# A change to a kernel

A Trainium2 kernel in Tile for eight cores. Each change is traced through the code before it is run; then its result is given, and at the end why.

## The inputs

From the reference program:

~~~python
kernel_name = 'mk_macaron_d1_jaxref_r4_12f82f'
_drawn_inputs = setup_float32
def setup_float32(seed: int=0):
    np.random.seed(seed)
    _w = jnp.asarray
    def _L0_attn_setup():
        import jax, jax.numpy as jnp
        import numpy as np
        import math
        B, T, E, H = (4, 512, 256, 16)
        D = E // H
        rng = jax.random.key(0)
        k1, k2, k3, k4, k5 = jax.random.split(rng, 5)
        scale_w = 1.0 / math.sqrt(E)
        return {'query': jax.random.normal(k1, (B, T, E), jnp.float32), 'key': jax.random.normal(k2, (B, T, E), jnp.float32), 'value': jax.random.normal(k3, (B, T, E), jnp.float32), 'in_proj_weight': jax.random.normal(k4, (3 * E, E), jnp.float32) * scale_w, 'out_proj_weight': jax.random.normal(k5, (E, E), jnp.float32) * scale_w}
    _L0_attn_in = _L0_attn_setup()
    def _L0_ffn_setup():
        import jax, jax.numpy as jnp
        import numpy as np
        E = 8
        K = 2
        D = 256
        B, N = (4, 1024)
        DC = 128
        key = jax.random.key(0)
        ks = jax.random.split(key, 6)
        x = jax.random.normal(ks[0], (B, N, D), jnp.float32)
        cond = jax.random.normal(ks[1], (B, N, DC), jnp.float32)
        mask = jnp.ones((B, N), jnp.float32)
        W_shared = jax.random.normal(ks[2], (D, D), jnp.float32) * 0.02
        W_expert = jax.random.normal(ks[3], (D, D), jnp.float32) * 0.02
        W_gate = jax.random.normal(ks[4], (D, E - 1), jnp.float32) * 0.02
        bias = jnp.zeros((D,), jnp.float32)
        return dict(x=x, cond=cond, mask=mask, W_shared=W_shared, W_expert=W_expert, W_gate=W_gate, bias=bias)
    _L0_ffn_in = _L0_ffn_setup()
    _d = {'L0_attn_query': _L0_attn_in['query'], 'L0_attn_key': _L0_attn_in['key'], 'L0_attn_value': _L0_attn_in['value'], 'L0_attn_in_proj_weight': _L0_attn_in['in_proj_weight'], 'L0_attn_out_proj_weight': _L0_attn_in['out_proj_weight'], 'L0_ffn_cond': _L0_ffn_in['cond'], 'L0_ffn_mask': _L0_ffn_in['mask'], 'L0_ffn_W_shared': _L0_ffn_in['W_shared'], 'L0_ffn_W_expert': _L0_ffn_in['W_expert'], 'L0_ffn_W_gate': _L0_ffn_in['W_gate'], 'L0_ffn_bias': _L0_ffn_in['bias']}
    _x0 = _d['L0_attn_query']
    _d['L0_attn_query'] = jax.random.normal(jax.random.fold_in(jax.random.key(0), 1), (8, 1024, 256), dtype=_x0.dtype)
    del _x0
    return _d
def setup_float32(seed=0):
    import zlib
    import numpy as np
    out = dict(_drawn_inputs(seed))
    spreads = {'L0_ffn_bias': (0.0, 0.1)}
    factors = {}
    for name, (base, spread) in spreads.items():
        noise = np.random.default_rng([zlib.crc32(name.encode()), seed]).standard_normal(out[name].shape)
        drawn = base * np.exp(spread * noise) if base else spread * noise
        out[name] = jnp.asarray(drawn.astype(out[name].dtype))
    for name, factor in factors.items():
        out[name] = (out[name] * factor).astype(out[name].dtype)
    return out
def setup_inputs():
    return {k: jnp.asarray(v).astype(jnp.bfloat16) for k, v in setup_float32(0).items()}
~~~

## The kernel

This version passes the check below.

~~~python
from concourse import mybir
import concourse.bass as bass
F32 = mybir.dt.float32
BF = mybir.dt.bfloat16
I32 = mybir.dt.int32
U16 = mybir.dt.uint16
ALU = mybir.AluOpType
ACTF = mybir.ActivationFunctionType
AX = mybir.AxisListType
LIMIT = 64.0
EPS = 1e-5
NT = 8
H = 16
VW = 17
LEAD = 2
CHECK_AFTER = 3
def input_shard_spec():
    return {"L0_attn_query": (("core_a", "core_b", "hbm"), None, None)}
def kernel(tc, ins, outs):
    nc = tc.nc
    x_in = ins["L0_attn_query"]
    out = outs[0]
    with (
        tc.sbuf_pool(name="const", bufs=1) as cp,
        tc.sbuf_pool(name="work", bufs=3) as wp,
        tc.sbuf_pool(name="probs", bufs=4) as pp,
        tc.psum_pool(name="ps_s", bufs=2) as ps_s,
        tc.psum_pool(name="ps_o", bufs=2) as ps_o,
        tc.psum_pool(name="ps_m", bufs=2) as ps_m,
    ):
        x_sb = cp.tile([128, NT, 256], BF, name="x_sb")
        xv = x_in[0].rearrange("(t p) e -> p t e", p=128)
        wse = cp.tile([128, 2, 2, 256], BF, name="wse")
        win = cp.tile([128, 6, 256], BF, name="win")
        wout = cp.tile([128, 2, 256], BF, name="wout")
        hb = cp.tile([128, 256], BF, name="hb")
        nc.sync.dma_start(out=wse[:, 0], in_=ins["L0_ffn_W_shared"].rearrange("(c p) e -> p c e", p=128))
        nc.scalar.dma_start(out=wse[:, 1], in_=ins["L0_ffn_W_expert"].rearrange("(c p) e -> p c e", p=128))
        nc.sync.dma_start(out=x_sb[:, 0:1, :], in_=xv[:, 0:1, :])
        nc.scalar.dma_start(out=win[:, 0:4], in_=ins["L0_attn_in_proj_weight"][0:512, :].rearrange("(c p) e -> p c e", p=128))
        nc.sync.dma_start(out=hb[:], in_=ins["L0_ffn_bias"].rearrange("(o e) -> o e", o=1).to_broadcast([128, 256]))
        nc.sync.dma_start(out=x_sb[:, 1:2, :], in_=xv[:, 1:2, :])
        nc.scalar.dma_start(out=win[:, 4:6], in_=ins["L0_attn_in_proj_weight"][512:768, :].rearrange("(c p) e -> p c e", p=128))
        nc.sync.dma_start(out=x_sb[:, 2:4, :], in_=xv[:, 2:4, :])
        nc.sync.dma_start(out=x_sb[:, 4:8, :], in_=xv[:, 4:8, :])
        nc.sync.dma_start(out=wout[:], in_=ins["L0_attn_out_proj_weight"].rearrange("(c p) e -> p c e", p=128))
        ident = cp.tile([128, 128], BF, name="ident")
        nc.gpsimd.memset(ident[:], 1.0)
        nc.gpsimd.affine_select(out=ident[:], in_=ident[:], pattern=[[-1, 128]], compare_op=ALU.is_equal,
                                fill=0.0, base=0, channel_multiplier=1)
        nhalf = cp.tile([128, 1], F32, name="nhalf")
        nc.gpsimd.memset(nhalf[:], -0.5)
        hmask = cp.tile([128, 8, 128], BF, name="hmask")
        nc.gpsimd.memset(hmask[:], 1.0)
        nc.gpsimd.affine_select(out=hmask[:], in_=hmask[:], pattern=[[-16, 8], [0, 128]], compare_op=ALU.is_ge,
                                fill=0.0, base=0, channel_multiplier=1)
        nc.gpsimd.affine_select(out=hmask[:], in_=hmask[:], pattern=[[16, 8], [0, 128]], compare_op=ALU.is_ge,
                                fill=0.0, base=15, channel_multiplier=-1)
        zeros = cp.tile([128, H * VW], BF, name="zeros")
        nc.gpsimd.memset(zeros[:], 0.0)
        ones = cp.tile([128, 128], F32, name="ones")
        nc.gpsimd.memset(ones[:], 1.0)
        NQ = NT
        qm = [cp.tile([128, 2, 8, 128], BF, name=f"qm{n}") for n in range(NQ)]
        for n in range(2, NQ):
            nc.gpsimd.memset(qm[n][:].bitcast(mybir.dt.uint32), 0)
        qkT = cp.tile([128, 4, NT * 128], BF, name="qkT")
        v_sb = cp.tile([128, NT, H, VW], BF, name="v_sb")
        nc.gpsimd.memset(v_sb[:, :, :, 16:17], 1.0)
        mabs = cp.tile([128, 4, 128], BF, name="mabs")
        hmaskf = cp.tile([128, 8], F32, name="hmaskf")
        nc.gpsimd.tensor_copy(hmaskf[:], hmask[:, :, 0])
        hb2 = cp.tile([128, 256], BF, name="hb2")
        nc.gpsimd.tensor_scalar(out=hb2[:], in0=hb[:], scalar1=0.5, scalar2=None, op0=ALU.mult)
        wcT = cp.tile([128, 2, 256], BF, name="wcT")
        wqkT = cp.tile([128, 2, 512], BF, name="wqkT")
        wvT = cp.tile([128, 2, 256], BF, name="wvT")
        woT = cp.tile([128, 2, 256], BF, name="woT")
        wsum = cp.tile([128, 2, 256], F32, name="wsum")
        wcen = cp.tile([128, 2, 256], BF, name="wcen")
        wmean = cp.tile([128, 2], F32, name="wmean")
        nc.vector.tensor_tensor(out=wsum[:], in0=wse[:, 0], in1=wse[:, 1], op=ALU.add)
        nc.vector.tensor_reduce(out=wmean[:], in_=wsum[:], axis=AX.X, op=ALU.add)
        nc.vector.tensor_scalar(out=wmean[:], in0=wmean[:], scalar1=1.0 / 256, scalar2=None, op0=ALU.mult)
        for fc in range(2):
            nc.vector.tensor_scalar(out=wcen[:, fc], in0=wsum[:, fc], scalar1=wmean[:, fc:fc + 1], scalar2=0.5,
                                    op0=ALU.subtract, op1=ALU.mult)
        def transpose_w(src, fc0):
            p = ps_m.tile([128, 2, 256], BF, name="pwt", tag="m")
            for ec in range(2):
                for fc in range(2):
                    nc.tensor.transpose(p[:, ec, fc * 128:(fc + 1) * 128], src[:, fc0 + fc, ec * 128:(ec + 1) * 128], ident[:])
            return p
        nc.scalar.copy(wcT[:], transpose_w(wcen, 0)[:])
        def load_qkv_weights():
            p = transpose_w(win, 0)
            nc.scalar.mul(wqkT[:, :, 0:256], p[:], 0.25)
            p = transpose_w(win, 2)
            nc.scalar.copy(wqkT[:, :, 256:512], p[:])
            p = transpose_w(win, 4)
            nc.scalar.copy(wvT[:], p[:])
        def load_o_weights():
            p = transpose_w(wout, 0)
            nc.vector.tensor_copy(woT[:], p[:])
        def evac(out_ap, in_ap, eng):
            if eng == "s":
                nc.scalar.copy(out_ap, in_ap)
            else:
                nc.vector.tensor_copy(out_ap, in_ap)
        def stats(src, name):
            st = wp.tile([128, 6], F32, name="st" + name)
            mv = wp.tile([128, 2], F32, name="mv" + name)
            rs = wp.tile([128, 1], F32, name="rs" + name)
            nc.vector.bn_stats(out=st[:], in_=src)
            nc.vector.bn_aggr(out=mv[:], in_=st[:])
            nc.vector.tensor_scalar(out=rs[:], in0=mv[:, 1:2], scalar1=EPS, scalar2=None, op0=ALU.add)
            nc.gpsimd.tensor_tensor(out=rs[:], in0=rs[:], in1=nhalf[:], op=ALU.pow)
            return mv, rs
        def transposed(src, name, eng):
            p = ps_m.tile([128, 2, 128], BF, name="pt" + name, tag="m")
            for ec in range(2):
                nc.tensor.transpose(p[:, ec, :], src[:, ec * 128:(ec + 1) * 128], ident[:])
            xt = wp.tile([128, 2, 128], BF, name="xt" + name)
            evac(xt[:], p[:], eng)
            return xt
        def ffn(src, dst, name, eng):
            _, rs = stats(src, name)
            xt = transposed(src, name, eng)
            xb = wp.tile([128, 256], F32, name="xb" + name)
            nc.gpsimd.tensor_tensor(out=xb[:], in0=src, in1=hb2[:], op=ALU.add)
            p = ps_m.tile([128, 256], F32, name="pf" + name, tag="m")
            for ec in range(2):
                nc.tensor.matmul(p[:], lhsT=xt[:, ec, :], rhs=wcT[:, ec, :], start=(ec == 0), stop=(ec == 1))
            nc.vector.scalar_tensor_tensor(out=dst, in0=p[:], scalar=rs[:], in1=xb[:], op0=ALU.mult, op1=ALU.add)
        x1 = [cp.tile([128, 256], BF, name=f"x1_{t}") for t in range(NT)]
        on = [cp.tile([128, 256], BF, name=f"on_{t}") for t in range(NT)]
        def prologue(t):
            eng = "s" if t < 2 else "v"
            ffn(x_sb[:, t, :], x1[t][:], "a", eng)
            if t == 0:
                load_qkv_weights()
            mv, rs = stats(x1[t][:], "b")
            xn = wp.tile([128, 256], BF, name="xn")
            nc.vector.tensor_scalar(out=xn[:], in0=x1[t][:], scalar1=mv[:, 0:1], scalar2=rs[:], op0=ALU.subtract, op1=ALU.mult)
            xt = transposed(xn, "b", eng)
            sl = slice(t * 128, (t + 1) * 128)
            p = ps_m.tile([128, 4, 128], F32, name="pqk", tag="m")
            for c in range(4):
                for ec in range(2):
                    nc.tensor.matmul(p[:, c, :], lhsT=wqkT[:, ec, c * 128:(c + 1) * 128],
                                     rhs=xt[:, ec, :], start=(ec == 0), stop=(ec == 1), skip_group_check=True)
            nc.vector.tensor_copy(qkT[:, 0:2, sl], p[:, 0:2, :])
            evac(qkT[:, 2:4, sl], p[:, 2:4, :], eng)
            q = qm[t % NQ]
            if t < 2:
                for c in range(2):
                    nc.vector.tensor_tensor(out=q[:, c], in0=qkT[:, c:c + 1, sl].to_broadcast([128, 8, 128]), in1=hmask[:], op=ALU.mult)
            else:
                for s in range(8):
                    nc.sync.dma_start(out=q[16 * s:16 * s + 16, :, s, :], in_=qkT[16 * s:16 * s + 16, 0:2, sl])
            pv = ps_m.tile([128, 256], F32, name="pv", tag="m")
            for ec in range(2):
                nc.tensor.matmul(pv[:], lhsT=xt[:, ec, :], rhs=wvT[:, ec, :], start=(ec == 0), stop=(ec == 1))
            evac(v_sb[:, t, :, 0:16], pv[:].rearrange("p (h d) -> p h d", d=16), eng)
            if t == 0:
                nc.vector.tensor_scalar(out=mabs[:].bitcast(U16), in0=qkT[:, :, sl].bitcast(U16), scalar1=0x7FFF, scalar2=None,
                                        op0=ALU.bitwise_and)
            else:
                ab = wp.tile([128, 4, 128], BF, name="ab")
                nc.vector.tensor_scalar(out=ab[:].bitcast(U16), in0=qkT[:, :, sl].bitcast(U16), scalar1=0x7FFF, scalar2=None,
                                        op0=ALU.bitwise_and)
                nc.vector.tensor_tensor(out=mabs[:], in0=mabs[:], in1=ab[:], op=ALU.max)
        safe = cp.tile([128, 1], I32, name="safe")
        def normalise(o, dst):
            rl = wp.tile([128, H, 1], F32, name="rl")
            nc.vector.reciprocal(rl[:], o[:, :, 16:17])
            nc.vector.tensor_tensor(out=dst.rearrange("p (h d) -> p h d", d=16), in0=o[:, :, 0:16],
                                    in1=rl[:].to_broadcast([128, H, 16]), op=ALU.mult)
        def attention(i):
            o = ps_o.tile([128, H, VW], F32, name="o")
            nc.tensor.matmul(o[:].rearrange("p h d -> p (h d)"), lhsT=ident[:], rhs=zeros[:], start=True, stop=False,
                             skip_group_check=True)
            q = qm[i % NQ]
            js = [i] + list(range(i))
            for n, j in enumerate(js):
                for c in range(2):
                    s = ps_s.tile([128, 8, 128], F32, name="s")
                    for hh in range(2):
                        nc.tensor.matmul(s[:, 4 * hh:4 * hh + 4, :], lhsT=qkT[:, 2 + c, j * 128:(j + 1) * 128],
                                         rhs=q[:, c, 4 * hh:4 * hh + 4, :], start=True, stop=True)
                    pt = pp.tile([128, 8, 128], BF, name="pt")
                    nc.scalar.activation(out=pt[:], in_=s[:], func=ACTF.Exp)
                    if j == i:
                        nc.gpsimd.affine_select(out=pt[:], in_=pt[:], pattern=[[0, 8], [1, 128]], compare_op=ALU.is_ge,
                                                fill=0.0, base=0, channel_multiplier=-1)
                    for h in range(8):
                        nc.tensor.matmul(o[:, c * 8 + h, :], lhsT=pt[:, h, :], rhs=v_sb[:, j, c * 8 + h, :],
                                         start=False, stop=(n == i and c == 1 and h == 7), skip_group_check=True)
            if i <= CHECK_AFTER:
                normalise(o, on[i][:])
            else:
                onf = wp.tile([128, 256], BF, name="onf")
                normalise(o, onf[:])
                nc.vector.copy_predicated(on[i][:], safe[:].to_broadcast([128, 256]), onf[:])
        every = [cp.tile([128, 8, 256], BF, name=f"every{t}") for t in range(NT)]
        mine = [cp.tile([128, 256], BF, name=f"mine{t}") for t in range(NT)]
        def post(i):
            xt = transposed(on[i], "c", "v")
            p = ps_m.tile([128, 256], F32, name="py", tag="m")
            for ec in range(2):
                nc.tensor.matmul(p[:], lhsT=xt[:, ec, :], rhs=woT[:, ec, :], start=(ec == 0), stop=(ec == 1))
            x2 = wp.tile([128, 256], BF, name="x2")
            nc.vector.tensor_tensor(out=x2[:], in0=p[:], in1=x1[i][:], op=ALU.add)
            ffn(x2[:], mine[i][:], "d", "v")
        def bound_check():
            mx = wp.tile([128, 4], F32, name="mx")
            nc.vector.tensor_reduce(out=mx[:], in_=mabs[:], axis=AX.X, op=ALU.max)
            pr = wp.tile([128, 2, 1], F32, name="pr")
            nc.vector.tensor_tensor(out=pr[:, :, 0], in0=mx[:, 0:2], in1=mx[:, 2:4], op=ALU.mult)
            pg = wp.tile([128, 2, 8], F32, name="pg")
            nc.vector.tensor_tensor(out=pg[:], in0=pr[:].to_broadcast([128, 2, 8]),
                                    in1=hmaskf[:].rearrange("p (o g) -> p o g", o=1).to_broadcast([128, 2, 8]), op=ALU.mult)
            pb = ps_m.tile([128, 16], F32, name="pb", tag="m")
            nc.tensor.matmul(pb[:], lhsT=ones[:], rhs=pg[:].rearrange("p c g -> p (c g)"), start=True, stop=True)
            bnd = wp.tile([128, 1], F32, name="bnd")
            nc.vector.tensor_reduce(out=bnd[:], in_=pb[:], axis=AX.X, op=ALU.max)
            nc.vector.tensor_scalar(out=safe[:], in0=bnd[:], scalar1=LIMIT, scalar2=None, op0=ALU.is_le)
        def exact_if_unsafe():
            flag = nc.values_load(safe[0:1, 0:1], min_val=0, max_val=1)
            with tc.If(flag == 0):
                for i in range(NT):
                    exact_attention(i)
        def exact_attention(i):
            q0, w = i * 128, (i + 1) * 128
            o = ps_o.tile([128, H, VW], F32, name="o")
            for h in range(H):
                c, s8 = divmod(h, 8)
                qs = wp.tile([128, 128], BF, name="qs")
                nc.vector.tensor_scalar(out=qs[:], in0=qkT[:, c, q0:q0 + 128], scalar1=hmaskf[:, s8:s8 + 1], scalar2=None, op0=ALU.mult)
                s = ps_s.tile([128, 8, 128], F32, name="s")
                sf = s[:].rearrange("p a b -> p (a b)")
                for k0 in range(0, w, 512):
                    k1 = min(w, k0 + 512)
                    nc.tensor.matmul(sf[:, k0:k1], lhsT=qs[:], rhs=qkT[:, 2 + c, k0:k1], start=True, stop=True)
                sm = wp.tile([128, 1024], F32, name="sm")
                nc.vector.tensor_copy(sm[:, 0:w], sf[:, 0:w])
                nc.gpsimd.affine_select(out=sm[:, q0:w], in_=sm[:, q0:w], pattern=[[-1, 128]], compare_op=ALU.is_ge,
                                        fill=-3.0e38, base=0, channel_multiplier=1)
                m1 = wp.tile([128, 1], F32, name="m1")
                nc.vector.tensor_reduce(out=m1[:], in_=sm[:, 0:w], axis=AX.X, op=ALU.max)
                nc.vector.tensor_scalar(out=m1[:], in0=m1[:], scalar1=-1.0, scalar2=None, op0=ALU.mult)
                pe = wp.tile([128, 1024], BF, name="pe")
                nc.scalar.activation(out=pe[:, 0:w], in_=sm[:, 0:w], func=ACTF.Exp, bias=m1[:])
                pT = ps_m.tile([128, 8, 128], BF, name="pT", tag="m")
                for j in range(i + 1):
                    nc.tensor.transpose(pT[:, j, :], pe[:, j * 128:(j + 1) * 128], ident[:])
                pt = pp.tile([128, 8, 128], BF, name="pt")
                nc.vector.tensor_copy(pt[:, 0:i + 1, :], pT[:, 0:i + 1, :])
                for j in range(i + 1):
                    nc.tensor.matmul(o[:, h, :], lhsT=pt[:, j, :], rhs=v_sb[:, j, h, :], start=(j == 0), stop=(j == i),
                                     skip_group_check=True)
            normalise(o, on[i][:])
        def send(i):
            with tc.collective(replica_groups=[list(range(8))], shared_outs=[every[i][:]], sems=1) as cc:
                (recv,) = cc.sems
                cc.remote_dma_broadcast_einops(every[i][:], mine[i][:], remote_sem=recv, repeat="R p f -> S p R f")
                cc.wait_inc(recv, 16, acquire=[every[i][:]])
            nc.sync.dma_start(out=out[:, i * 128:(i + 1) * 128, :].rearrange("r p f -> p r f"), in_=every[i][:])
        for i in range(CHECK_AFTER + 1, NT):
            nc.gpsimd.memset(on[i][:], 0.0)
        for t in range(LEAD):
            prologue(t)
        done = 0
        for i in range(CHECK_AFTER + 1):
            lead = LEAD + 2 * i
            for t in range(lead, min(NT, lead + 2)):
                prologue(t)
            attention(i)
        load_o_weights()
        bound_check()
        exact_if_unsafe()
        for i in range(CHECK_AFTER + 1):
            post(i)
            send(i)
        for i in range(CHECK_AFTER + 1, NT):
            attention(i)
            post(i)
            send(i)
~~~

## The check

Each version is built for the chip and then run in the instruction-level simulator with its race detector on. The run must end, and the outputs must be finite and agree with the reference within bounds. A version can fail by a data race, a semaphore race, a deadlock, NaN or inf, wrong values, a read of memory that it has not written, or a refusal by the build. The simulator fills memory that was never written with NaN and refuses most reads of bytes that still belong to an earlier tile. Tile gives a tile its slot at its first write; tiles of one tag take their slots in the order in which the code first writes them, while other ready work may be reordered; a deadlock over slots is found when the kernel is built. The race detector takes semaphore waits and drains, with what follows from them, as order. Queue order serves between TensorE's matmuls and transposes, except in the row-tile case below; on another engine it does not order a compute instruction's write after an earlier compute instruction's read, whatever the distance. It also counts as data races, when nothing orders them, two engines on one PSUM bank and 32-partition quadrant, reads included; two matmuls from different row tiles of one tiling mode into one bank and quadrant; and two Pool instructions in which different Q7 cores both read or both write the same 16 partitions, the cores being counted from each operand's start partition. A wait on an engine's compute instruction covers its earlier compute instructions. Most reads of SBUF or PSUM bytes last written under another tensor's name are refused, padding included.

## Change 1, to the kernel above

~~~diff
--- before.py
+++ after.py
@@ -7,13 +7,14 @@
 ALU = mybir.AluOpType
 ACTF = mybir.ActivationFunctionType
 AX = mybir.AxisListType
+PE = mybir.EngineType.PE
 LIMIT = 64.0
+SCALE = 0.25
 EPS = 1e-5
 NT = 8
 H = 16
 VW = 17
-LEAD = 2
-CHECK_AFTER = 3
+CHECK_AFTER = 4
 def input_shard_spec():
     return {"L0_attn_query": (("core_a", "core_b", "hbm"), None, None)}
 def kernel(tc, ins, outs):
@@ -23,145 +24,146 @@
     with (
         tc.sbuf_pool(name="const", bufs=1) as cp,
         tc.sbuf_pool(name="work", bufs=3) as wp,
-        tc.sbuf_pool(name="probs", bufs=4) as pp,
-        tc.psum_pool(name="ps_s", bufs=2) as ps_s,
+        tc.sbuf_pool(name="probs", bufs=6) as pp,
+        tc.psum_pool(name="ps_s", bufs=1) as ps_s,
         tc.psum_pool(name="ps_o", bufs=2) as ps_o,
-        tc.psum_pool(name="ps_m", bufs=2) as ps_m,
+        tc.psum_pool(name="ps_m", bufs=1) as ps_m,
     ):
         x_sb = cp.tile([128, NT, 256], BF, name="x_sb")
         xv = x_in[0].rearrange("(t p) e -> p t e", p=128)
-        wse = cp.tile([128, 2, 2, 256], BF, name="wse")
-        win = cp.tile([128, 6, 256], BF, name="win")
-        wout = cp.tile([128, 2, 256], BF, name="wout")
+        xT = cp.tile([128, 2, NT * 128], BF, name="xT")
+        wsT = cp.tile([128, 2, 256], BF, name="wsT")
+        weT = cp.tile([128, 2, 256], BF, name="weT")
+        wiT = cp.tile([128, 2, 768], BF, name="wiT")
+        woT = cp.tile([128, 2, 256], BF, name="woT")
         hb = cp.tile([128, 256], BF, name="hb")
-        nc.sync.dma_start(out=wse[:, 0], in_=ins["L0_ffn_W_shared"].rearrange("(c p) e -> p c e", p=128))
-        nc.scalar.dma_start(out=wse[:, 1], in_=ins["L0_ffn_W_expert"].rearrange("(c p) e -> p c e", p=128))
-        nc.sync.dma_start(out=x_sb[:, 0:1, :], in_=xv[:, 0:1, :])
-        nc.scalar.dma_start(out=win[:, 0:4], in_=ins["L0_attn_in_proj_weight"][0:512, :].rearrange("(c p) e -> p c e", p=128))
-        nc.sync.dma_start(out=hb[:], in_=ins["L0_ffn_bias"].rearrange("(o e) -> o e", o=1).to_broadcast([128, 256]))
-        nc.sync.dma_start(out=x_sb[:, 1:2, :], in_=xv[:, 1:2, :])
-        nc.scalar.dma_start(out=win[:, 4:6], in_=ins["L0_attn_in_proj_weight"][512:768, :].rearrange("(c p) e -> p c e", p=128))
-        nc.sync.dma_start(out=x_sb[:, 2:4, :], in_=xv[:, 2:4, :])
-        nc.sync.dma_start(out=x_sb[:, 4:8, :], in_=xv[:, 4:8, :])
-        nc.sync.dma_start(out=wout[:], in_=ins["L0_attn_out_proj_weight"].rearrange("(c p) e -> p c e", p=128))
+        nc.sync.dma_start_transpose(out=wsT[:], in_=ins["L0_ffn_W_shared"][:, :])
+        nc.scalar.dma_start(out=x_sb[:, 0:2, :], in_=xv[:, 0:2, :])
+        nc.sync.dma_start_transpose(out=weT[:], in_=ins["L0_ffn_W_expert"][:, :])
+        nc.scalar.dma_start(out=hb[:], in_=ins["L0_ffn_bias"].rearrange("(o e) -> o e", o=1).to_broadcast([128, 256]))
+        nc.sync.dma_start_transpose(out=xT[:, :, 0:256], in_=x_in[0, 0:256, :])
+        nc.scalar.dma_start(out=x_sb[:, 2:8, :], in_=xv[:, 2:8, :])
+        nc.sync.dma_start_transpose(out=wiT[:], in_=ins["L0_attn_in_proj_weight"][:, :])
+        nc.sync.dma_start_transpose(out=xT[:, :, 256:1024], in_=x_in[0, 256:1024, :])
+        nc.sync.dma_start_transpose(out=woT[:], in_=ins["L0_attn_out_proj_weight"][:, :])
+        cofs = cp.tile([128, 128], BF, name="cofs")
+        nc.vector.memset(cofs[:], -1.0 / 256)
         ident = cp.tile([128, 128], BF, name="ident")
-        nc.gpsimd.memset(ident[:], 1.0)
+        nc.vector.memset(ident[:], 1.0)
         nc.gpsimd.affine_select(out=ident[:], in_=ident[:], pattern=[[-1, 128]], compare_op=ALU.is_equal,
                                 fill=0.0, base=0, channel_multiplier=1)
+        cdia = cp.tile([128, 128], BF, name="cdia")
+        nc.vector.tensor_tensor(out=cdia[:], in0=ident[:], in1=cofs[:], op=ALU.add)
         nhalf = cp.tile([128, 1], F32, name="nhalf")
-        nc.gpsimd.memset(nhalf[:], -0.5)
-        hmask = cp.tile([128, 8, 128], BF, name="hmask")
-        nc.gpsimd.memset(hmask[:], 1.0)
-        nc.gpsimd.affine_select(out=hmask[:], in_=hmask[:], pattern=[[-16, 8], [0, 128]], compare_op=ALU.is_ge,
+        nc.vector.memset(nhalf[:], -0.5)
+        hmask = cp.tile([128, 8], F32, name="hmask")
+        nc.vector.memset(hmask[:], 1.0)
+        nc.gpsimd.affine_select(out=hmask[:], in_=hmask[:], pattern=[[-16, 8]], compare_op=ALU.is_ge,
                                 fill=0.0, base=0, channel_multiplier=1)
-        nc.gpsimd.affine_select(out=hmask[:], in_=hmask[:], pattern=[[16, 8], [0, 128]], compare_op=ALU.is_ge,
+        nc.gpsimd.affine_select(out=hmask[:], in_=hmask[:], pattern=[[16, 8]], compare_op=ALU.is_ge,
                                 fill=0.0, base=15, channel_multiplier=-1)
-        zeros = cp.tile([128, H * VW], BF, name="zeros")
-        nc.gpsimd.memset(zeros[:], 0.0)
+        parm = cp.tile([128, 2], F32, name="parm")
+        nc.vector.tensor_reduce(out=parm[:], in_=hmask[:].rearrange("p (g r) -> p r g", r=2), axis=AX.X, op=ALU.add)
         ones = cp.tile([128, 128], F32, name="ones")
-        nc.gpsimd.memset(ones[:], 1.0)
-        NQ = NT
-        qm = [cp.tile([128, 2, 8, 128], BF, name=f"qm{n}") for n in range(NQ)]
-        for n in range(2, NQ):
-            nc.gpsimd.memset(qm[n][:].bitcast(mybir.dt.uint32), 0)
+        hb2 = cp.tile([128, 256], BF, name="hb2")
+        nc.vector.tensor_scalar(out=hb2[:], in0=hb[:], scalar1=0.5, scalar2=None, op0=ALU.mult)
         qkT = cp.tile([128, 4, NT * 128], BF, name="qkT")
+        qm = cp.tile([128, 2, 2, NT * 128], BF, name="qm")
         v_sb = cp.tile([128, NT, H, VW], BF, name="v_sb")
-        nc.gpsimd.memset(v_sb[:, :, :, 16:17], 1.0)
         mabs = cp.tile([128, 4, 128], BF, name="mabs")
-        hmaskf = cp.tile([128, 8], F32, name="hmaskf")
-        nc.gpsimd.tensor_copy(hmaskf[:], hmask[:, :, 0])
-        hb2 = cp.tile([128, 256], BF, name="hb2")
-        nc.gpsimd.tensor_scalar(out=hb2[:], in0=hb[:], scalar1=0.5, scalar2=None, op0=ALU.mult)
         wcT = cp.tile([128, 2, 256], BF, name="wcT")
-        wqkT = cp.tile([128, 2, 512], BF, name="wqkT")
-        wvT = cp.tile([128, 2, 256], BF, name="wvT")
-        woT = cp.tile([128, 2, 256], BF, name="woT")
-        wsum = cp.tile([128, 2, 256], F32, name="wsum")
-        wcen = cp.tile([128, 2, 256], BF, name="wcen")
-        wmean = cp.tile([128, 2], F32, name="wmean")
-        nc.vector.tensor_tensor(out=wsum[:], in0=wse[:, 0], in1=wse[:, 1], op=ALU.add)
-        nc.vector.tensor_reduce(out=wmean[:], in_=wsum[:], axis=AX.X, op=ALU.add)
-        nc.vector.tensor_scalar(out=wmean[:], in0=wmean[:], scalar1=1.0 / 256, scalar2=None, op0=ALU.mult)
-        for fc in range(2):
-            nc.vector.tensor_scalar(out=wcen[:, fc], in0=wsum[:, fc], scalar1=wmean[:, fc:fc + 1], scalar2=0.5,
-                                    op0=ALU.subtract, op1=ALU.mult)
-        def transpose_w(src, fc0):
-            p = ps_m.tile([128, 2, 256], BF, name="pwt", tag="m")
-            for ec in range(2):
-                for fc in range(2):
-                    nc.tensor.transpose(p[:, ec, fc * 128:(fc + 1) * 128], src[:, fc0 + fc, ec * 128:(ec + 1) * 128], ident[:])
-            return p
-        nc.scalar.copy(wcT[:], transpose_w(wcen, 0)[:])
-        def load_qkv_weights():
-            p = transpose_w(win, 0)
-            nc.scalar.mul(wqkT[:, :, 0:256], p[:], 0.25)
-            p = transpose_w(win, 2)
-            nc.scalar.copy(wqkT[:, :, 256:512], p[:])
-            p = transpose_w(win, 4)
-            nc.scalar.copy(wvT[:], p[:])
-        def load_o_weights():
-            p = transpose_w(wout, 0)
-            nc.vector.tensor_copy(woT[:], p[:])
+        s4 = ps_s.tile([128, 4, 2, 256], F32, name="s4")
+        banks = [ps_m.tile([128, 2, 256], F32, name=f"bank{b}") for b in range(2)]
+        turn = [0]
+        def scratch(dims, dtype):
+            k = turn[0] = turn[0] + 1
+            ap = banks[k % 2][:, k // 2 % 2, :]
+            if dtype == BF:
+                ap = ap.bitcast(BF)
+            ap = ap[:, 0:dims[0] * (dims[1] if len(dims) > 1 else 1)]
+            return ap.rearrange("p (a b) -> p a b", a=dims[0]) if len(dims) > 1 else ap
         def evac(out_ap, in_ap, eng):
             if eng == "s":
                 nc.scalar.copy(out_ap, in_ap)
             else:
                 nc.vector.tensor_copy(out_ap, in_ap)
-        def stats(src, name):
-            st = wp.tile([128, 6], F32, name="st" + name)
-            mv = wp.tile([128, 2], F32, name="mv" + name)
-            rs = wp.tile([128, 1], F32, name="rs" + name)
+        def stats(src, name, bufs=None, half=False):
+            st = wp.tile([128, 6], F32, name="st" + name, bufs=bufs)
+            mv = wp.tile([128, 2], F32, name="mv" + name, bufs=bufs)
+            rs = wp.tile([128, 1], F32, name="rs" + name, bufs=bufs)
             nc.vector.bn_stats(out=st[:], in_=src)
             nc.vector.bn_aggr(out=mv[:], in_=st[:])
-            nc.vector.tensor_scalar(out=rs[:], in0=mv[:, 1:2], scalar1=EPS, scalar2=None, op0=ALU.add)
+            nc.vector.tensor_scalar(out=rs[:], in0=mv[:, 1:2], scalar1=EPS, scalar2=4.0 if half else 1.0, op0=ALU.add, op1=ALU.mult)
             nc.gpsimd.tensor_tensor(out=rs[:], in0=rs[:], in1=nhalf[:], op=ALU.pow)
             return mv, rs
         def transposed(src, name, eng):
-            p = ps_m.tile([128, 2, 128], BF, name="pt" + name, tag="m")
+            p = scratch((2, 128), BF)
             for ec in range(2):
                 nc.tensor.transpose(p[:, ec, :], src[:, ec * 128:(ec + 1) * 128], ident[:])
             xt = wp.tile([128, 2, 128], BF, name="xt" + name)
-            evac(xt[:], p[:], eng)
+            evac(xt[:], p, eng)
             return xt
-        def ffn(src, dst, name, eng):
-            _, rs = stats(src, name)
-            xt = transposed(src, name, eng)
-            xb = wp.tile([128, 256], F32, name="xb" + name)
+        def residual(src, name, bufs=None):
+            xb = wp.tile([128, 256], F32, name="xb" + name, bufs=bufs)
             nc.gpsimd.tensor_tensor(out=xb[:], in0=src, in1=hb2[:], op=ALU.add)
-            p = ps_m.tile([128, 256], F32, name="pf" + name, tag="m")
-            for ec in range(2):
-                nc.tensor.matmul(p[:], lhsT=xt[:, ec, :], rhs=wcT[:, ec, :], start=(ec == 0), stop=(ec == 1))
-            nc.vector.scalar_tensor_tensor(out=dst, in0=p[:], scalar=rs[:], in1=xb[:], op0=ALU.mult, op1=ALU.add)
+            return xb
+        def ffn_mm(lhs, rs, xb, dst, name):
+            p = scratch((256,), F32)
+            for ec in range(2):
+                nc.tensor.matmul(p, lhsT=lhs(ec), rhs=wcT[:, ec, :], start=(ec == 0), stop=(ec == 1))
+            nc.vector.scalar_tensor_tensor(out=dst, in0=p, scalar=rs[:], in1=xb[:], op0=ALU.mult, op1=ALU.add)
         x1 = [cp.tile([128, 256], BF, name=f"x1_{t}") for t in range(NT)]
         on = [cp.tile([128, 256], BF, name=f"on_{t}") for t in range(NT)]
-        def prologue(t):
-            eng = "s" if t < 2 else "v"
-            ffn(x_sb[:, t, :], x1[t][:], "a", eng)
-            if t == 0:
-                load_qkv_weights()
+        live = {}
+        def centre(w, first):
+            if first:
+                live["pc"] = [scratch((256,), F32) for _ in range(2)]
+            for ec in range(2):
+                for k in range(2):
+                    nc.tensor.matmul(live["pc"][ec], lhsT=(cdia if k == ec else cofs)[:], rhs=w[:, k, :],
+                                     start=(first and k == 0), stop=(not first and k == 1), skip_group_check=True)
+            if not first:
+                nc.scalar.copy(wcT[:, 0], live["pc"][0])
+                nc.vector.tensor_copy(wcT[:, 1], live["pc"][1])
+        def a1(t):
+            _, rs = stats(x_sb[:, t, :], "a", half=True)
+            live["a", t] = rs, residual(x_sb[:, t, :], "a")
+        def a2(t):
+            rs, xb = live.pop(("a", t))
+            ffn_mm(lambda ec: xT[:, ec, t * 128:(t + 1) * 128], rs, xb, x1[t][:], "a")
             mv, rs = stats(x1[t][:], "b")
             xn = wp.tile([128, 256], BF, name="xn")
             nc.vector.tensor_scalar(out=xn[:], in0=x1[t][:], scalar1=mv[:, 0:1], scalar2=rs[:], op0=ALU.subtract, op1=ALU.mult)
-            xt = transposed(xn, "b", eng)
+            live["n", t] = xn
+        def b1(t):
+            live["nT", t] = transposed(live.pop(("n", t)), "b", "s" if t < 2 else "v")
+        def b2(t):
+            xt = live["nT", t]
             sl = slice(t * 128, (t + 1) * 128)
-            p = ps_m.tile([128, 4, 128], F32, name="pqk", tag="m")
-            for c in range(4):
-                for ec in range(2):
-                    nc.tensor.matmul(p[:, c, :], lhsT=wqkT[:, ec, c * 128:(c + 1) * 128],
-                                     rhs=xt[:, ec, :], start=(ec == 0), stop=(ec == 1), skip_group_check=True)
-            nc.vector.tensor_copy(qkT[:, 0:2, sl], p[:, 0:2, :])
-            evac(qkT[:, 2:4, sl], p[:, 2:4, :], eng)
-            q = qm[t % NQ]
+            p = [scratch((2, 128,), F32) for _ in range(2)]
+            for qk in range(2):
+                for c in range(2):
+                    for ec in range(2):
+                        nc.tensor.matmul(p[qk][:, c, :], lhsT=wiT[:, ec, (2 * qk + c) * 128:(2 * qk + c + 1) * 128],
+                                         rhs=xt[:, ec, :], start=(ec == 0), stop=(ec == 1), skip_group_check=True)
             if t < 2:
-                for c in range(2):
-                    nc.vector.tensor_tensor(out=q[:, c], in0=qkT[:, c:c + 1, sl].to_broadcast([128, 8, 128]), in1=hmask[:], op=ALU.mult)
+                for r in range(2):
+                    nc.scalar.activation(out=qm[:, :, r, sl], in_=p[0], func=ACTF.Copy, scale=parm[:, r:r + 1])
+                nc.vector.tensor_copy(qkT[:, 2:4, sl], p[1])
+                nc.vector.tensor_copy(qkT[:, 0:2, sl], p[0])
             else:
-                for s in range(8):
-                    nc.sync.dma_start(out=q[16 * s:16 * s + 16, :, s, :], in_=qkT[16 * s:16 * s + 16, 0:2, sl])
-            pv = ps_m.tile([128, 256], F32, name="pv", tag="m")
-            for ec in range(2):
-                nc.tensor.matmul(pv[:], lhsT=xt[:, ec, :], rhs=wvT[:, ec, :], start=(ec == 0), stop=(ec == 1))
-            evac(v_sb[:, t, :, 0:16], pv[:].rearrange("p (h d) -> p h d", d=16), eng)
+                nc.vector.tensor_copy(qkT[:, 0:2, sl], p[0])
+                for r in range(2):
+                    nc.vector.tensor_scalar(out=qm[:, :, r, sl], in0=qkT[:, 0:2, sl], scalar1=parm[:, r:r + 1], scalar2=None, op0=ALU.mult)
+                nc.vector.tensor_copy(qkT[:, 2:4, sl], p[1])
+        def b3(t):
+            xt = live.pop(("nT", t))
+            pv = scratch((256,), F32)
+            for ec in range(2):
+                nc.tensor.matmul(pv, lhsT=xt[:, ec, :], rhs=wiT[:, ec, 512:768], start=(ec == 0), stop=(ec == 1))
+            evac(v_sb[:, t, :, 0:16], pv.rearrange("p (h d) -> p h d", d=16), "s" if t < 2 else "v")
+        def b4(t):
+            sl = slice(t * 128, (t + 1) * 128)
             if t == 0:
                 nc.vector.tensor_scalar(out=mabs[:].bitcast(U16), in0=qkT[:, :, sl].bitcast(U16), scalar1=0x7FFF, scalar2=None,
                                         op0=ALU.bitwise_and)
@@ -176,42 +178,67 @@
             nc.vector.reciprocal(rl[:], o[:, :, 16:17])
             nc.vector.tensor_tensor(out=dst.rearrange("p (h d) -> p h d", d=16), in0=o[:, :, 0:16],
                                     in1=rl[:].to_broadcast([128, H, 16]), op=ALU.mult)
-        def attention(i):
-            o = ps_o.tile([128, H, VW], F32, name="o")
-            nc.tensor.matmul(o[:].rearrange("p h d -> p (h d)"), lhsT=ident[:], rhs=zeros[:], start=True, stop=False,
-                             skip_group_check=True)
-            q = qm[i % NQ]
-            js = [i] + list(range(i))
-            for n, j in enumerate(js):
-                for c in range(2):
-                    s = ps_s.tile([128, 8, 128], F32, name="s")
-                    for hh in range(2):
-                        nc.tensor.matmul(s[:, 4 * hh:4 * hh + 4, :], lhsT=qkT[:, 2 + c, j * 128:(j + 1) * 128],
-                                         rhs=q[:, c, 4 * hh:4 * hh + 4, :], start=True, stop=True)
-                    pt = pp.tile([128, 8, 128], BF, name="pt")
-                    nc.scalar.activation(out=pt[:], in_=s[:], func=ACTF.Exp)
-                    if j == i:
-                        nc.gpsimd.affine_select(out=pt[:], in_=pt[:], pattern=[[0, 8], [1, 128]], compare_op=ALU.is_ge,
-                                                fill=0.0, base=0, channel_multiplier=-1)
-                    for h in range(8):
-                        nc.tensor.matmul(o[:, c * 8 + h, :], lhsT=pt[:, h, :], rhs=v_sb[:, j, c * 8 + h, :],
-                                         start=False, stop=(n == i and c == 1 and h == 7), skip_group_check=True)
-            if i <= CHECK_AFTER:
-                normalise(o, on[i][:])
-            else:
-                onf = wp.tile([128, 256], BF, name="onf")
-                normalise(o, onf[:])
-                nc.vector.copy_predicated(on[i][:], safe[:].to_broadcast([128, 256]), onf[:])
+        def key_tiles(i):
+            if i <= 1:
+                return list(range(i + 1))
+            return list(range(i - 1)) + [i, i - 1]
+        chunks = [(i, j, c, m) for i in range(NT) for m, j in enumerate(key_tiles(i)) for c in range(2)]
+        probs = {}
+        def scores(n):
+            i, j, c, _ = chunks[n]
+            half = n % 2
+            for g in range(4):
+                rows = slice(32 * g, 32 * g + 32)
+                nc.tensor.matmul(s4[:, g, half, :], lhsT=qkT[rows, 2 + c, j * 128:(j + 1) * 128],
+                                 rhs=qm[rows, c, :, i * 128:(i + 1) * 128], start=True, stop=True,
+                                 tile_position=(32 * g, 0), skip_group_check=True)
+            pt = pp.tile([128, 8, 128], BF, name="pt")
+            nc.scalar.activation(out=pt[:].rearrange("p (g r) q -> p g (r q)", g=4), in_=s4[:, :, half, :], func=ACTF.Exp, scale=SCALE)
+            if j == i:
+                nc.gpsimd.affine_select(out=pt[:], in_=pt[:], pattern=[[0, 8], [1, 128]], compare_op=ALU.is_ge,
+                                        fill=0.0, base=0, channel_multiplier=-1)
+            probs[n] = pt
+        o_of = {}
+        left = {i: 2 * (i + 1) for i in range(NT)}
+        def weigh(n):
+            i, j, c, _ = chunks[n]
+            first = i not in o_of
+            if first:
+                o_of[i] = ps_o.tile([128, H, VW], F32, name="o")
+            o = o_of[i]
+            left[i] -= 1
+            pt = probs.pop(n)
+            for h in range(8):
+                nc.tensor.matmul(o[:, c * 8 + h, :], lhsT=pt[:, h, :], rhs=v_sb[:, j, c * 8 + h, :],
+                                 start=(first and h == 0), stop=(left[i] == 0 and h == 7), skip_group_check=True)
+            if left[i] == 0:
+                if i <= CHECK_AFTER:
+                    normalise(o, on[i][:])
+                else:
+                    onf = wp.tile([128, 256], BF, name="onf")
+                    normalise(o, onf[:])
+                    nc.vector.copy_predicated(on[i][:], safe[:].to_broadcast([128, 256]), onf[:])
         every = [cp.tile([128, 8, 256], BF, name=f"every{t}") for t in range(NT)]
         mine = [cp.tile([128, 256], BF, name=f"mine{t}") for t in range(NT)]
-        def post(i):
-            xt = transposed(on[i], "c", "v")
-            p = ps_m.tile([128, 256], F32, name="py", tag="m")
-            for ec in range(2):
-                nc.tensor.matmul(p[:], lhsT=xt[:, ec, :], rhs=woT[:, ec, :], start=(ec == 0), stop=(ec == 1))
+        def c1(i):
+            live["oT", i] = transposed(on[i], "c", "v")
+        def c2(i):
+            xt = live.pop(("oT", i))
+            p = scratch((256,), F32)
+            for ec in range(2):
+                nc.tensor.matmul(p, lhsT=xt[:, ec, :], rhs=woT[:, ec, :], start=(ec == 0), stop=(ec == 1))
             x2 = wp.tile([128, 256], BF, name="x2")
-            nc.vector.tensor_tensor(out=x2[:], in0=p[:], in1=x1[i][:], op=ALU.add)
-            ffn(x2[:], mine[i][:], "d", "v")
+            nc.vector.tensor_tensor(out=x2[:], in0=p, in1=x1[i][:], op=ALU.add)
+            live["x2", i] = x2
+        def d1(i):
+            x2 = live["x2", i]
+            live["x2T", i] = transposed(x2, "d", "v")
+            _, rs = stats(x2[:], "d", half=True)
+            live["d", i] = rs, residual(x2[:], "d")
+        def d2(i):
+            xt = live.pop(("x2T", i))
+            rs, xb = live.pop(("d", i))
+            ffn_mm(lambda ec: xt[:, ec, :], rs, xb, mine[i][:], "d")
         def bound_check():
             mx = wp.tile([128, 4], F32, name="mx")
             nc.vector.tensor_reduce(out=mx[:], in_=mabs[:], axis=AX.X, op=ALU.max)
@@ -219,70 +246,140 @@
             nc.vector.tensor_tensor(out=pr[:, :, 0], in0=mx[:, 0:2], in1=mx[:, 2:4], op=ALU.mult)
             pg = wp.tile([128, 2, 8], F32, name="pg")
             nc.vector.tensor_tensor(out=pg[:], in0=pr[:].to_broadcast([128, 2, 8]),
-                                    in1=hmaskf[:].rearrange("p (o g) -> p o g", o=1).to_broadcast([128, 2, 8]), op=ALU.mult)
-            pb = ps_m.tile([128, 16], F32, name="pb", tag="m")
-            nc.tensor.matmul(pb[:], lhsT=ones[:], rhs=pg[:].rearrange("p c g -> p (c g)"), start=True, stop=True)
+                                    in1=hmask[:].rearrange("p (o g) -> p o g", o=1).to_broadcast([128, 2, 8]), op=ALU.mult)
+            pb = scratch((16,), F32)
+            nc.tensor.matmul(pb, lhsT=ones[:], rhs=pg[:].rearrange("p c g -> p (c g)"), start=True, stop=True)
             bnd = wp.tile([128, 1], F32, name="bnd")
-            nc.vector.tensor_reduce(out=bnd[:], in_=pb[:], axis=AX.X, op=ALU.max)
-            nc.vector.tensor_scalar(out=safe[:], in0=bnd[:], scalar1=LIMIT, scalar2=None, op0=ALU.is_le)
-        def exact_if_unsafe():
-            flag = nc.values_load(safe[0:1, 0:1], min_val=0, max_val=1)
-            with tc.If(flag == 0):
-                for i in range(NT):
-                    exact_attention(i)
+            nc.vector.tensor_reduce(out=bnd[:], in_=pb, axis=AX.X, op=ALU.max)
+            nc.vector.tensor_scalar(out=safe[:], in0=bnd[:], scalar1=LIMIT / SCALE, scalar2=None, op0=ALU.is_le)
         def exact_attention(i):
             q0, w = i * 128, (i + 1) * 128
             o = ps_o.tile([128, H, VW], F32, name="o")
             for h in range(H):
                 c, s8 = divmod(h, 8)
                 qs = wp.tile([128, 128], BF, name="qs")
-                nc.vector.tensor_scalar(out=qs[:], in0=qkT[:, c, q0:q0 + 128], scalar1=hmaskf[:, s8:s8 + 1], scalar2=None, op0=ALU.mult)
-                s = ps_s.tile([128, 8, 128], F32, name="s")
-                sf = s[:].rearrange("p a b -> p (a b)")
-                for k0 in range(0, w, 512):
-                    k1 = min(w, k0 + 512)
-                    nc.tensor.matmul(sf[:, k0:k1], lhsT=qs[:], rhs=qkT[:, 2 + c, k0:k1], start=True, stop=True)
-                sm = wp.tile([128, 1024], F32, name="sm")
-                nc.vector.tensor_copy(sm[:, 0:w], sf[:, 0:w])
+                nc.vector.tensor_scalar(out=qs[:], in0=qkT[:, c, q0:w], scalar1=hmask[:, s8:s8 + 1], scalar2=SCALE,
+                                        op0=ALU.mult, op1=ALU.mult)
+                sm = wp.tile([128, 1024], F32, name="sm", bufs=1)
+                for k0 in range(0, w, 256):
+                    k1 = min(w, k0 + 256)
+                    s = scratch((256,), F32)
+                    nc.tensor.matmul(s[:, 0:k1 - k0], lhsT=qs[:], rhs=qkT[:, 2 + c, k0:k1], start=True, stop=True)
+                    nc.vector.tensor_copy(sm[:, k0:k1], s[:, 0:k1 - k0])
                 nc.gpsimd.affine_select(out=sm[:, q0:w], in_=sm[:, q0:w], pattern=[[-1, 128]], compare_op=ALU.is_ge,
                                         fill=-3.0e38, base=0, channel_multiplier=1)
                 m1 = wp.tile([128, 1], F32, name="m1")
                 nc.vector.tensor_reduce(out=m1[:], in_=sm[:, 0:w], axis=AX.X, op=ALU.max)
                 nc.vector.tensor_scalar(out=m1[:], in0=m1[:], scalar1=-1.0, scalar2=None, op0=ALU.mult)
-                pe = wp.tile([128, 1024], BF, name="pe")
+                pe = wp.tile([128, 1024], BF, name="pe", bufs=1)
                 nc.scalar.activation(out=pe[:, 0:w], in_=sm[:, 0:w], func=ACTF.Exp, bias=m1[:])
-                pT = ps_m.tile([128, 8, 128], BF, name="pT", tag="m")
-                for j in range(i + 1):
-                    nc.tensor.transpose(pT[:, j, :], pe[:, j * 128:(j + 1) * 128], ident[:])
                 pt = pp.tile([128, 8, 128], BF, name="pt")
-                nc.vector.tensor_copy(pt[:, 0:i + 1, :], pT[:, 0:i + 1, :])
+                for j0 in range(0, i + 1, 4):
+                    j1 = min(i + 1, j0 + 4)
+                    pT = scratch((4, 128,), BF)
+                    for j in range(j0, j1):
+                        nc.tensor.transpose(pT[:, j - j0, :], pe[:, j * 128:(j + 1) * 128], ident[:])
+                    nc.vector.tensor_copy(pt[:, j0:j1, :], pT[:, 0:j1 - j0, :])
                 for j in range(i + 1):
                     nc.tensor.matmul(o[:, h, :], lhsT=pt[:, j, :], rhs=v_sb[:, j, h, :], start=(j == 0), stop=(j == i),
                                      skip_group_check=True)
             normalise(o, on[i][:])
-        def send(i):
-            with tc.collective(replica_groups=[list(range(8))], shared_outs=[every[i][:]], sems=1) as cc:
-                (recv,) = cc.sems
-                cc.remote_dma_broadcast_einops(every[i][:], mine[i][:], remote_sem=recv, repeat="R p f -> S p R f")
-                cc.wait_inc(recv, 16, acquire=[every[i][:]])
-            nc.sync.dma_start(out=out[:, i * 128:(i + 1) * 128, :].rearrange("r p f -> p r f"), in_=every[i][:])
-        for i in range(CHECK_AFTER + 1, NT):
-            nc.gpsimd.memset(on[i][:], 0.0)
-        for t in range(LEAD):
-            prologue(t)
-        done = 0
-        for i in range(CHECK_AFTER + 1):
-            lead = LEAD + 2 * i
-            for t in range(lead, min(NT, lead + 2)):
-                prologue(t)
-            attention(i)
-        load_o_weights()
-        bound_check()
-        exact_if_unsafe()
-        for i in range(CHECK_AFTER + 1):
-            post(i)
-            send(i)
-        for i in range(CHECK_AFTER + 1, NT):
-            attention(i)
-            post(i)
-            send(i)
+        start_of = {i: i * (i + 1) for i in range(NT)}
+        steps = {}
+        def at(slot, fn, *a):
+            steps.setdefault(slot, []).append((fn, a))
+        for t in range(2, NT):
+            at(5 * t - 9, a2, t)
+            at(5 * t - 9, a1, t + 1) if t + 1 < NT else None
+            at(5 * t - 6, b1, t)
+            at(5 * t - 5, b2, t)
+            at(5 * t - 4, b3, t)
+            at(5 * t - 2, b4, t)
+        lag = {}
+        for n, (i, j, c, m) in enumerate(chunks):
+            lag.setdefault(n + (2 if i == j else 0), []).append(n)
+        def run(lo, hi):
+            for n in range(lo, hi):
+                if n + 2 < len(chunks):
+                    scores(n + 2)
+                for k in lag.get(n, []):
+                    weigh(k)
+                    i = chunks[k][0]
+                    if left[i] == 0:
+                        last = i == NT - 1
+                        for d, fn in enumerate((c1, c2, d1, d2)):
+                            at(n + 1 + d, fn, i)
+                for fn, a in steps.pop(n, []):
+                    fn(*a)
+        split = start_of[CHECK_AFTER + 1]
+        with tc.manual_schedule(engines={PE}):
+            a1(0)
+            centre(wsT, True)
+            centre(weT, False)
+            a1(1)
+            a2(0)
+            a2(1)
+            b1(0)
+            b2(0)
+            nc.gpsimd.memset(v_sb[:, :, :, 16:17], 1.0)
+            scores(0)
+            scores(1)
+            b3(0)
+            a1(2)
+            b1(1)
+            b2(1)
+            b3(1)
+            b4(0)
+            b4(1)
+            for k in sorted(k for k in steps if k < 0):
+                for fn, a in steps.pop(k):
+                    fn(*a)
+            nc.gpsimd.memset(ones[:], 1.0)
+            for i in range(CHECK_AFTER + 1, NT):
+                nc.gpsimd.memset(on[i][:], 0.0)
+            run(0, split)
+            for k in sorted(steps):
+                if any(fn in (a2, b1, b2, b3, b4) for fn, _ in steps[k]):
+                    for fn, a in [s for s in steps[k] if s[0] in (a2, b1, b2, b3, b4)]:
+                        fn(*a)
+                    steps[k] = [s for s in steps[k] if s[0] not in (a2, b1, b2, b3, b4)]
+            bound_check()
+        flag = nc.values_load(safe[0:1, 0:1], min_val=0, max_val=1)
+        with tc.If(flag == 0):
+            for i in range(NT):
+                exact_attention(i)
+                if any(s[0] is d2 and s[1] == (i,) for k in steps for s in steps[k]) or i > CHECK_AFTER:
+                    continue
+                c1(i), c2(i), d1(i), d2(i)
+        with tc.collective(replica_groups=[list(range(8))], shared_outs=[e[:] for e in every], sems=NT) as cc:
+            def send(i):
+                cc.remote_dma_broadcast_einops(every[i][:], mine[i][:], remote_sem=cc.sems[i], repeat="R p f -> S p R f")
+            def receive(i):
+                cc.wait_inc(cc.sems[i], 16, acquire=[every[i][:]])
+                nc.sync.dma_start(out=out[:, i * 128:(i + 1) * 128, :].rearrange("r p f -> p r f"), in_=every[i][:])
+            real_d2 = d2
+            sent = [i for i in range(CHECK_AFTER + 1) if ("x2", i) in live and ("d", i) not in live and ("x2T", i) not in live
+                    and not any(s[0] is d2 and s[1] == (i,) for k in steps for s in steps[k])]
+            for i in sent:
+                send(i)
+            got = []
+            def finish(i):
+                real_d2(i)
+                send(i)
+            for k in steps:
+                steps[k] = [(finish if f is d2 else f, a) for f, a in steps[k]]
+            d2 = finish
+            with tc.manual_schedule(engines={PE}):
+                for i in sent:
+                    at(split + 6, receive, i)
+                for i in range(NT):
+                    if i not in sent and i < NT - 1:
+                        at(start_of[i + 1] + 12, receive, i)
+                run(split, len(chunks))
+                for k in sorted(steps):
+                    pass
+                while steps:
+                    k = min(steps)
+                    for fn, a in steps.pop(k):
+                        fn(*a)
+                receive(NT - 1)
~~~

### Trace

1. Hunks in order.
   - Constants: `PE` and `SCALE` are added, `LEAD` goes, and `CHECK_AFTER` becomes 4.
   - Pools: `probs` has 6 bufs; `ps_s` and `ps_m` have 1.
   - Loads: weights and x come through `dma_start_transpose` on sync.
   - Masks: `cofs`, `cdia`, a [128,8] `hmask` and `parm` are built. `qm` becomes one tile [128,2,2,1024].
   - PSUM: `s4`, two `banks` tiles and the `scratch` rotation.
   - Prologue: it is split into a1, a2, b1 to b4; `centre` replaces the `wsum`, `wmean` and `wcen` centring.
   - Attention: it is split into `scores(n)` and `weigh(n)` over `chunks`.
   - Tail: c1, c2, d1, d2, then a slot table `steps`, `run`, and one collective with 8 semaphores.

2. PSUM space. `s4` is 4·2·256·4 = 8192 B, four banks. Each of `bank0` and `bank1` is 2·256·4 = 2048 B, one bank. `o` is 16·17·4 = 1088 B, padded to a bank, with two bufs. The sum is 4 + 2 + 2 = 8 banks, exactly the PSUM.

3. Do the row tiles collide? `s4[:, g, half, :]` starts at g·2048 + half·1024 B, so row tile 32g always writes bank g and no other row tile does. The exp reads all four banks while the next `scores` writes the other half of each bank. That is a PE and ACT pair on one bank, but both are accesses of the one tile `s4`, whose same-bank pairs Tile orders.

4. `centre`. `turn` goes to 1 and 2, so `pc[0]` is bank 1 half 0 and `pc[1]` is bank 0 half 1. The second call uses start False, and no other scratch matmul lies between the two calls. The partial sums are therefore kept, as the Trainium skill's PSUM page has it for `has_written`. 255/256 fits bf16 exactly. The dropped 0.5 reappears as the factor 4.0 before the power -0.5. The values agree.

5. `weigh`: does omitting the zero matmul leave stale sums? `start=(first and h == 0)` clears the bank's bits. Heads 1 to 7 and the other c then overwrite at their first touch and add afterwards. PE order is fixed by `manual_schedule`. Closed.

6. Slots of `o`. lag[2] = [0, 2] and lag[3] = [1, 3]: o0 and o1 are open, and o0 is normalised at n = 3. At n = 6, lag[6] = [4, 6] opens o2 in the slot o0 has left. Two bufs suffice. At n = 28 and 29, chunks 26 to 29 finish i = 4, so nothing is open at split = 30 except the probs of chunks 30 and 31. Those hold 2 of 6 slots.

7. `parm`: `hmask` viewed as "p r g" and summed over g gives 1 where (p // 16) % 2 equals r. In 32 rows at 32g, r selects head 2g + r, matching pt's "(g r)" view. Correct.

8. New name `qm`: who writes each 128-column block before `scores` reads it? The reads are `rhs=qm[rows, c, :, i * 128:(i + 1) * 128]`. The only writes are in `b2(t)`, into `qm[:, :, r, sl]` with sl = t·128 to (t+1)·128. The old whole-tile memsets of `qm[n]` are gone, so nothing else fills it.

9. First trips. Before `run`, the code calls b2(0), then `scores(0)` and `scores(1)`, which read block 0. b2(1) follows. `run(0, split)` at n = 0 calls `scores(2)`, which reads block 1. Those are covered.

10. Slots for t = 2: `at(5 * t - 9, a2, t)` is slot 1, b1 is slot 4, b2 is slot 5, b3 is slot 6, b4 is slot 8. None is negative, so the loop `for k in sorted(k for k in steps if k < 0)` executes nothing.

11. Chunks: i = 0 has 2 (0, 1), i = 1 has 4 (2 to 5), i = 2 begins at 6, agreeing with `start_of[2]` = 2·3 = 6. In `run`, at n = 4, `scores(n + 2)` is `scores(6)`, with i = 2, j = 0, c = 0. It reads `qm[rows, 0, :, 256:384]`. At that point b2(2) has not been issued: it belongs to slot 5, popped at the end of trip n = 5.

12. Could the scheduler still put the write first? Tile tracks dependencies by trace order, so the later `qm` write is a write after that read and waits for it. The four matmuls sit in a PE manual schedule as well. Nothing turns them round, so block 2 is read before any instruction has written it. At n = 5, `scores(7)` also precedes `steps.pop(5)` and reads c = 1 likewise.

13. t = 3: b2 is at slot 10 and start_of[3] = 12. `scores(12)` is issued at n = 10, ahead of `steps.pop(10)`: the same fault by one position. t = 4: b2 is at slot 15 and `scores(20)` at n = 18, which is fine. t = 5: slot 20 against n = 28, fine. t = 6 and t = 7 are at slots 25 and 30; the code after `run(0, split)` flushes the rest before they are needed.

14. Tail, briefly. `sent` holds 0 to 3, since d2(4) lies at slot 33; the If skips i = 4 for the same reason, and c1(4) runs afterwards on the final `on[4]`. Each tile has its own semaphore and one wait of 16. Whether the flat [128,256] output beside the [32,2,128] moving operand in `scores` is accepted by the builder is not shown.

15. Weighing. The read of `qm` block 2 is certain on every schedule and comes early, well before any collective. The bytes belong to `qm` itself but have never been written, so the simulator holds NaN there. The forecast is a failure as a read of never-written memory. The nearest alternative is that the same read is reported only as the NaN it carries through the exp into the outputs.

Verdict before the run: it reads memory that it has not written, or goes out of bounds (chance of passing: 4 in 100).

### Result

The version deadlocked.

~~~text
concourse.bass_interp.DeadlockException: Deadlock detected!
Tile pt_1144 (needed by I-1129, BassTileConditionalBlock from kernel.py::348) is waiting for a slot of tag 'pt' (without tag= or offset=, a tile's tag is its name) of pool 'probs' (bufs=6); only 2 of that tag's slots are held (by pt_1036, pt_1061), but this control-flow block can't start until as many are free as its body uses.
If the tiles on a line above must be live at the same time, raise bufs= for their tag or give some of them another tag.
Core 0, ins I-4781, InstRemoteDMABroadcastHostgenTriggerAnt from kernel.py::356 deadlocked waiting for instruction I-1429, InstTensorScalarPtr from kernel.py::114 to complete in instruction I-4781
Core 0, ins I-4782, InstRemoteDMABroadcastHostgenTriggerAnt from kernel.py::356 deadlocked waiting for instruction I-1761, InstTensorScalarPtr from kernel.py::114 to complete in instruction I-4782
Core 0, ins I-4782, InstRemoteDMABroadcastHostgenTriggerAnt from kernel.py::356 deadlocked waiting for instruction I-4781, InstRemoteDMABroadcastHostgenTriggerAnt from kernel.py::356 to start in instruction I-4782
Core 0, ins I-4783, InstRemoteDMABroadcastHostgenTriggerAnt from kernel.py::356 deadlocked waiting for instruction I-4782, InstRemoteDMABroadcastHostgenTriggerAnt from kernel.py::356 to start in instruction I-4783
Core 0, ins I-4792, InstActivation from kernel.py::196 deadlocked waiting for instruction I-4761, InstTensorCopy from kernel.py::282 to start in instruction I-4792
Core 0, ins I-4794, InstMatmult from kernel.py::212 dead
~~~

## Trying a fix

The message says the conditional block cannot start: its tile pt_1144 needs tag 'pt' of 'probs' (bufs=6), while pt_1036 and pt_1061 hold two slots. `run(0, split)` ends at n = 29, having issued `scores(30)` and `scores(31)`; their `weigh` calls come after the If. `exact_attention` makes 16 tiles named "pt" per call, so the body claims all six slots, and four are free. The lookahead `scores(n + 2)` across the split set it off. A repair must keep the body off that tag; its own tag does so and preserves the lookahead. The printed broadcast and exp waits follow from the block; the last line is cut. Steps 11 to 13 also hold: `scores(6)` and `scores(12)` precede b2(2) and b2(3), so those slots move too.

~~~diff
--- before.py
+++ after.py
@@ -274,5 +274,5 @@
                 pe = wp.tile([128, 1024], BF, name="pe", bufs=1)
                 nc.scalar.activation(out=pe[:, 0:w], in_=sm[:, 0:w], func=ACTF.Exp, bias=m1[:])
-                pt = pp.tile([128, 8, 128], BF, name="pt")
+                pt = pp.tile([128, 8, 128], BF, name="ptx", bufs=2)
                 for j0 in range(0, i + 1, 4):
                     j1 = min(i + 1, j0 + 4)
@@ -290,10 +290,10 @@
             steps.setdefault(slot, []).append((fn, a))
         for t in range(2, NT):
-            at(5 * t - 9, a2, t)
-            at(5 * t - 9, a1, t + 1) if t + 1 < NT else None
-            at(5 * t - 6, b1, t)
-            at(5 * t - 5, b2, t)
-            at(5 * t - 4, b3, t)
-            at(5 * t - 2, b4, t)
+            at(5 * t - 11, a2, t)
+            at(5 * t - 11, a1, t + 1) if t + 1 < NT else None
+            at(5 * t - 8, b1, t)
+            at(5 * t - 7, b2, t)
+            at(5 * t - 6, b3, t)
+            at(5 * t - 4, b4, t)
         lag = {}
         for n, (i, j, c, m) in enumerate(chunks):
~~~

The If then needs no 'pt' slot, so the two carried tiles may stay. The new tag adds 4096 B per partition to roughly 125 KiB, which fits. b2(2) moves to slot 3, before `scores(6)` in trip 4, and b2(3) to slot 8, before `scores(12)` in trip 10; a2(2) and a1(3) at slot -1 run in the existing negative loop. The remaining risk is a fault in the collective tail or the row-tiled matmuls that the deadlock hid. Chance of passing: 77 in 100.

The patched version passed the check.

The run confirms that the two hunks together pass; neither was run alone, so the slot shift is not separately proven, and the patched version was not run on a chip. The patch cures the deadlock by letting the two carried tiles stay held. The lookahead is kept. Keeping the body off the tag, as the text before the run demands, is one way and not the only one: holding back `scores(30)` and `scores(31)` until after the `If` would also leave all six slots free, but would lose the lookahead there; that was not run. The patch gives up SBUF for the new tag and lets at most two of the body's `ptx` tiles be live at once. The printed lines show no further tag held across the `If`.

## Why change 1 failed

The deciding rule is in the message: a control-flow block starts only when as many slots of a tag are free as its body uses; tiles whose readers are held behind the block cannot give theirs back first. The first kernel also took `pt` from `pp` inside the `If`, but each `attention(i)` before it had consumed its tiles.

The patch also moves a second fault's lines. A read must come after a write in the order in which the code issues the two, because Tile takes its dependencies from that order; a later write only waits for the read. Before the change each `prologue(t)` filled its query tile before the `attention(i)` that read it.

On a chip. The build stops while the instructions are being ordered, so no program exists and nothing reaches a chip.

The trace in hindsight. Step 6 stopped short. Its count, "Those hold 2 of 6 slots", is right, but it closed there, as if four free slots were enough. It never set that count against the `If` body between the two `run` calls, where `exact_attention` takes tag `pt` 8·16 = 128 times. Step 14 reached the `If` but looked only at which tiles it skips. Tile schedules an `If` as a unit that nothing outside can interleave with, so holders consumed after it should have raised the question.

The finding of steps 8 to 13 holds in the code, but no run reported it, because the build stopped first. Step 15's forecast of the result failed for that reason. The patched version does not have this fault: `at(5 * t - 7, b2, t)` puts `b2(2)` at slot 3 and `b2(3)` at slot 8, each ahead of the first `scores` call that reads its block.

To carry over. When a software pipeline is split around a conditional block, list the tiles still unconsumed at the split and compare their pool tags with those the block's body takes. The body must find its full number of slots free without help from any reader that is held behind the block.
